# A change to a kernel

A Trainium2 kernel in raw Bass. Each change is traced through the code before it is run; then its result is given, and at the end why.

## The inputs

From the reference program:

~~~python
kernel_name = 'mk_adaln_attn_ffn_d4_seqx_r8_e0e7a2'
~~~

The reference program's inputs, by name, type and shape:

~~~text
x: float32 [2, 512, 128]
cond_64: float32 [2, 64]
fside_16xSxS_0: float32 [16, 512, 512]
mask_BxS_bf1: bool [2, 512]
mask_BxS_bk0: bool [2, 512]
L0_cond_g_norm: float32 [128]
L0_cond_Wq: float32 [128, 1024]
L0_cond_Wkv: float32 [128, 128]
L0_cond_q_scale: float32 [64]
L0_cond_k_scale: float32 [64]
L0_cond_null_attn_bias: float32 [16]
L0_cond_w0: float32 [1, 128]
L0_cond_b0: float32 [128]
L0_cond_g0: float32 [128]
L0_cond_w1: float32 [128, 128]
L0_cond_b1: float32 [128]
L0_cond_g1: float32 [128]
L0_cond_w2: float32 [128, 16]
L0_cond_b2: float32 [16]
L0_cond_Wout: float32 [1024, 128]
L0_cond_g_out: float32 [128]
L0_attn_Wq: float32 [128, 128]
L0_attn_Wk: float32 [128, 128]
L0_attn_Wv: float32 [128, 128]
L0_attn_Wo: float32 [128, 128]
L0_attn_rel: float32 [16, 129]
L0_attn_ln_gamma: float32 [128]
L0_attn_ln_beta: float32 [128]
L0_cond2_g_in: float32 [128]
L0_cond2_null_attn_bias: float32 [16]
L0_cond2_Wq: float32 [128, 1024]
L0_cond2_Wkv: float32 [128, 128]
L0_cond2_Wo: float32 [1024, 128]
L0_cond2_g_out: float32 [128]
L0_ffn_gate_weight: float32 [8, 128]
L0_ffn_gate_up_proj: float32 [8, 256, 128]
L0_ffn_down_proj: float32 [8, 128, 128]
L0_ffn_similarity_matrix: float32 [8, 8]
L1_cond_wt: float32 [8, 128]
L1_cond_wg: float32 [8, 64]
L1_cond_w_gate: float32 [8, 128, 64]
L1_cond_w_up: float32 [8, 128, 64]
L1_cond_w_down: float32 [8, 64, 128]
L1_cond_sw_gate: float32 [128, 128]
L1_cond_sw_up: float32 [128, 128]
L1_cond_sw_down: float32 [128, 128]
L1_attn_w_qkv: float32 [128, 384]
L1_attn_proj_matrix: float32 [16, 8, 32]
L1_attn_w_out: float32 [128, 128]
L1_attn_b_out: float32 [128]
L1_cond2_g_in: float32 [128]
L1_cond2_null_attn_bias: float32 [16]
L1_cond2_Wq: float32 [128, 1024]
L1_cond2_Wkv: float32 [128, 128]
L1_cond2_Wo: float32 [1024, 128]
L1_cond2_g_out: float32 [128]
L1_ffn_W1: float32 [128, 512]
L1_ffn_b1: float32 [512]
L1_ffn_quantum_phases: float32 [512]
L1_ffn_quantum_weights_real: float32 [512]
L1_ffn_quantum_weights_imag: float32 [512]
L1_ffn_W2: float32 [512, 128]
L1_ffn_b2: float32 [128]
L2_cond_wt: float32 [8, 128]
L2_cond_wg: float32 [8, 64]
L2_cond_w_gate: float32 [8, 128, 64]
L2_cond_w_up: float32 [8, 128, 64]
L2_cond_w_down: float32 [8, 64, 128]
L2_cond_sw_gate: float32 [128, 128]
L2_cond_sw_up: float32 [128, 128]
L2_cond_sw_down: float32 [128, 128]
L2_attn_Wq: float32 [128, 128]
L2_attn_bq: float32 [128]
L2_attn_Wk: float32 [128, 16]
L2_attn_bk: float32 [16]
L2_attn_Wv: float32 [128, 16]
L2_attn_bv: float32 [16]
L2_attn_Wo: float32 [128, 128]
L2_attn_bo: float32 [128]
L2_cond2_wt: float32 [8, 128]
L2_cond2_wg: float32 [8, 64]
L2_cond2_w_gate: float32 [8, 128, 64]
L2_cond2_w_up: float32 [8, 128, 64]
L2_cond2_w_down: float32 [8, 64, 128]
L2_cond2_sw_gate: float32 [128, 128]
L2_cond2_sw_up: float32 [128, 128]
L2_cond2_sw_down: float32 [128, 128]
L2_ffn_Wr: float32 [8, 128]
L2_ffn_br: float32 [8]
L2_ffn_W1: float32 [8, 512, 128]
L2_ffn_b1: float32 [8, 512]
L2_ffn_W2: float32 [8, 128, 512]
L2_ffn_b2: float32 [8, 128]
L3_cond_wt: float32 [8, 128]
L3_cond_wg: float32 [8, 64]
L3_cond_w_gate: float32 [8, 128, 64]
L3_cond_w_up: float32 [8, 128, 64]
L3_cond_w_down: float32 [8, 64, 128]
L3_cond_sw_gate: float32 [128, 128]
L3_cond_sw_up: float32 [128, 128]
L3_cond_sw_down: float32 [128, 128]
L3_attn_Wq: float32 [4, 128, 128]
L3_attn_Wk: float32 [4, 128, 128]
L3_attn_Wv: float32 [4, 128, 128]
L3_attn_Wo: float32 [4, 128, 128]
L3_attn_bo: float32 [4, 128]
L3_attn_ln1_g: float32 [4, 128]
L3_attn_ln1_b: float32 [4, 128]
L3_attn_W1: float32 [4, 128, 512]
L3_attn_b1: float32 [4, 512]
L3_attn_W2: float32 [4, 512, 128]
L3_attn_b2: float32 [4, 128]
L3_attn_ln2_g: float32 [4, 128]
L3_attn_ln2_b: float32 [4, 128]
L3_cond2_g_norm: float32 [128]
L3_cond2_Wq: float32 [128, 1024]
L3_cond2_Wkv: float32 [128, 128]
L3_cond2_q_scale: float32 [64]
L3_cond2_k_scale: float32 [64]
L3_cond2_null_attn_bias: float32 [16]
L3_cond2_w0: float32 [1, 128]
L3_cond2_b0: float32 [128]
L3_cond2_g0: float32 [128]
L3_cond2_w1: float32 [128, 128]
L3_cond2_b1: float32 [128]
L3_cond2_g1: float32 [128]
L3_cond2_w2: float32 [128, 16]
L3_cond2_b2: float32 [16]
L3_cond2_Wout: float32 [1024, 128]
L3_cond2_g_out: float32 [128]
L3_ffn_router_w: float32 [128, 8]
L3_ffn_router_b: float32 [8]
L3_ffn_w1: float32 [8, 128, 512]
L3_ffn_b1: float32 [8, 512]
L3_ffn_w2: float32 [8, 512, 128]
L3_ffn_b2: float32 [8, 128]
~~~

## The kernel

This version passes the check below. Parts that the changes do not touch are left out, as marked.

~~~python
from contextlib import ExitStack
import concourse.bass as bass
from concourse import mybir
F32 = mybir.dt.float32
BF16 = mybir.dt.bfloat16
I32 = mybir.dt.int32
U8 = mybir.dt.uint8
ALU = mybir.AluOpType
ACT = mybir.ActivationFunctionType
AX = mybir.AxisListType
P = 128
B, N, D = 2, 512, 128
TOK = B * N
# ... lines 14 to 16 left out
DH = 64
INNER = HEADS * DH
E = 8
# ... lines 20 to 26 left out
    def __call__(self, ins, wait=True):
# ... lines 28 to 77 left out
def keep_busy(pe, bank, C, n):
    for _ in range(n):
        pe.matmul(bank, C.identb[:, :], C.filler[:, :], start=True, stop=True, skip_group_check=True)
def layer_norm(nc, name, src, dst, gain, shift=None, dst_cols=None, ident=None, tiles=NT, ahead=(), keep=None):
    only_cols = dst is None
    with Stage(nc, name) as st:
# ... lines 84 to 152 left out
        def _(act):
# ... lines 154 to 156 left out
            if dst_cols is not None:
# ... lines 158 to 161 left out
                if not only_cols:
                    act.activation(cols, last, ACT.Copy)
# ... lines 164 to 168 left out
        def _(pe):
            if keep:
                keep_busy(pe, spare[:, :], keep, KEEP_NORM)
# ... lines 172 to 177 left out
def rows_to_columns(nc, name, src, dst_cols, ident):
    with Stage(nc, name) as st:
# ... lines 180 to 193 left out
        def _(act):
            act.wait_ge(turned_ready, 2)
            act.activation(dst_cols[:, N:2 * N], turned[:, TPB:NT, :], ACT.Copy)
# ... lines 197 to 216 left out
def shared_kv(nc, name, xn_cols, wkv, null_kv, kT, k_null, v_rows, v_null, C, k_gain=None, q_gain=None, loads=None, copies=()):
    with Stage(nc, name) as st:
# ... lines 219 to 253 left out
        def _(pe):
# ... lines 255 to 258 left out
            if k_gain is not None:
                keep_busy(pe, spare[:, :], C, 8)
                pe.wait_ge(null_sq, 1)
                pe.matmul(nn[:, :], ones[0:DH, :], sqn[0:DH, 0:1], start=True, stop=True).then_inc(null_len, 1)
            keep_busy(pe, spare[:, :], C, 4 if k_gain is None else 14)
# ... lines 264 to 269 left out
        def _(act):
# ... lines 271 to 274 left out
            act.activation(kT[:, N:TOK], turned[:, TPB:NT, :], ACT.Copy)
# ... lines 276 to 315 left out
def plain_queries(nc, name, x_cols, w, qT, groups, scale=1.0):
    with Stage(nc, name) as st:
# ... lines 318 to 330 left out
        def _(act):
            for j in range(0, jobs, 2):
                act.wait_ge(q_out, j + 1)
                act.activation(qT[:, j // B, j % B * N:(j % B + 1) * N], ps[:, j % 8, :], ACT.Copy, scale=scale)\
# ... lines 335 to 341 left out
def unit_queries(nc, name, xn_cols, wq, scale, rq, qT, ident, T, key, loads):
    W = TPB * HEADS
    with Stage(nc, name) as st:
# ... lines 345 to 359 left out
        def _(pe):
            def turn(t):
                pe.wait_ge(scaled, t + 1)
                if t >= 2:
                    pe.wait_ge(t_dve, t - 1)
                    pe.wait_ge(t_act, t - 1)
                for pair in range(HEADS // 2):
                    last = pe.transpose(turned[:, t % 2, pair // 4, pair % 4 * P:(pair % 4 + 1) * P],
                                        raw[:, t, pair * P:(pair + 1) * P], ident[:, :])
                last.then_inc(turned_ready, 1)
# ... lines 370 to 376 left out
            for t in range(NT):
                turn(t)
        @block.scalar
        def _(act):
# ... lines 381 to 383 left out
            for t in range(NT):
# ... lines 385 to 388 left out
                act.activation(raw[:, t, :], q[:, t % 2, :], ACT.Copy).then_inc(q_read, 1)
# ... lines 390 to 392 left out
            for t in range(NT):
                act.wait_ge(turned_ready, t + 1)
                act.activation(qT[:, 4:8, t * P:(t + 1) * P], turned[:, t % 2, 1, :].rearrange("p (h q) -> p h q", q=P),
                               ACT.Copy).then_inc(t_act, 1)
# ... lines 397 to 447 left out
        self.place, self.engine, self.count, self.freed = {}, {}, {}, []
# ... lines 449 to 467 left out
def attend(nc, name, qT, kT, v, C, span, mask=None, nnull=None, pnull=None, toeplitz=None, side=None, loads=None, copies=(), ahead=()):
# ... lines 469 to 474 left out
    with Stage(nc, name) as st:
        bias = st.sb("bias", [P, 4, TPB, N]) if side is not None else None
        S = st.sb("S", [P, 2, TPB, 2, N + 1])
# ... lines 478 to 484 left out
        psT = st.ps("psT", [P, 3, N])
        psO = st.ps("psO", [P, N])
# ... lines 487 to 491 left out
        t_in = {"dve": t_dve, "act": t_act}
# ... lines 493 to 519 left out
        def _(pool):
# ... lines 521 to 526 left out
            def null_column(s):
# ... lines 528 to 531 left out
                pool.tensor_copy(S[:, s % 2, :, :, 0], nnull[:, b * TPB:(b + 1) * TPB, 2 * pair:2 * pair + 2])\
                    .then_inc(nulls_in, 1)
            def null_weight(s):
                pair, b = unit(s)
                pool.tensor_tensor(pnull[:, b * TPB:(b + 1) * TPB, 2 * pair:2 * pair + 2], S[:, s % 2, :, :, 0],
# ... lines 537 to 558 left out
        def _(pe):
# ... lines 560 to 575 left out
            def bank(block):
                n = turns.place[block]
                if n >= 3:
                    engine, count = turns.freed[n - 3]
                    pe.wait_ge(t_in[engine], count)
                return n % 3
            def turn(i):
                s, qt = step(i)
                pe.wait_ge(probs, 2 * i + 2)
                for heads in head_groups(qt):
                    k, col = bank((s, qt, heads[0])), 0
                    for h in heads:
                        for kb in range(qt + 1):
                            last = pe.transpose(psT[:, k, col:col + P], S[:, s % 2, qt, h, 1 + kb * P:1 + (kb + 1) * P],
                                                C.ident[:, :])
                            col += P
                    last.then_inc(t_out, 1)
            def turn_inverse(s):
                pe.wait_ge(spread_in, s + 1)
                k = bank((s, "inverse"))
                for qt in range(TPB):
                    last = pe.transpose(psT[:, k, qt * P:(qt + 1) * P], spread[:, s % 2, qt, :], C.ident[:, :])
                last.then_inc(t_out, 1)
            def values(s, blocks):
                pair, b = unit(s)
                if 0 in blocks:
                    for engine, count in turns.copied(s).items():
                        pe.wait_ge(t_in[engine], count)
                    if s >= 1:
                        pe.wait_ge(o_in, s)
                for kb in blocks:
                    for h in range(2):
                        r = rows(pair, h)
                        stationary = v[:, b * TPB + kb, :] if len(v.shape) == 3 else v[:, b * TPB + kb, 2 * pair + h, :]
                        last = pe.matmul(psO[r, kb * P:N], stationary, PT[:, s % 2, h, kb, kb * P:N],
# ... lines 611 to 614 left out
            for i in range(STEPS + 2 * TPB):
                if i < STEPS:
                    scores(i)
                if 2 <= i < STEPS + 2:
                    turn(i - 2)
# ... lines 620 to 625 left out
        def _(act):
            def exps(i, h):
# ... lines 628 to 631 left out
                x = S[:, s % 2, qt, h, 1 - null:1 + (qt + 1) * P]
                act.activation(x, x, ACT.Exp, bias=nmax[:, s % 2, qt, h:h + 1], scale=-1.0,
                               accum_out=rsum[:, s % 2, qt, h:h + 1]).then_inc(probs, 1)
            def copy_turned(i):
                s, qt = step(i)
                for heads in head_groups(qt):
                    block = s, qt, heads[0]
                    if turns.engine[block] == "act":
# ... lines 640 to 643 left out
                        act.activation(PT[:, s % 2, h:h + m, 0:qt + 1, qt * P:(qt + 1) * P],
                                       psT[:, k, 0:m * (qt + 1) * P].rearrange("p (h k q) -> p h k q", h=m, q=P),
                                       ACT.Copy).then_inc(t_act, 1)
            def copy_inverse(s):
# ... lines 648 to 650 left out
                act.activation(inverse[:, s % 2, :], psT[:, turns.place[s, "inverse"] % 3, :], ACT.Copy)\
                    .then_inc(t_act, 1)
            load_table(act, st, ACT.Exp, C.ident[:, 0:1])
# ... lines 654 to 663 left out
        def _(dve):
            def negate(i, h):
# ... lines 666 to 672 left out
                dve.tensor_tensor_reduce(out=S[:, s % 2, qt, h, 1:1 + n], in0=psS[:, i % 2 * 2 + h, 0:n], in1=add,
# ... lines 674 to 676 left out
            def copy_turned(i):
                s, qt = step(i)
                for heads in head_groups(qt):
                    block = s, qt, heads[0]
                    if turns.engine[block] == "dve":
# ... lines 682 to 685 left out
                        dve.tensor_copy(PT[:, s % 2, h:h + m, 0:qt + 1, qt * P:(qt + 1) * P],
                                        psT[:, k, 0:m * (qt + 1) * P].rearrange("p (h k q) -> p h k q", h=m, q=P))\
# ... lines 688 to 691 left out
            def outputs(s):
# ... lines 693 to 696 left out
                dve.tensor_tensor(qT[r, group(pair), b * N:(b + 1) * N], psO[r, :], inverse[r, s % 2, :], ALU.mult)\
# ... lines 698 to 710 left out
def null_scores(nc, name, xn_cols, wq, k_null, bias, nnull, C, rq=None):
    with Stage(nc, name) as st:
# ... lines 713 to 726 left out
        def _(pe):
            pe.wait_ge(spread_ready, 1)
            pe.matmul(row[:, 0:DH], spread[:, :], C.ident[:, 0:DH], start=True, stop=True).then_inc(row_ready, 1)
            keep_busy(pe, spare[:, :], C, 8)
# ... lines 731 to 748 left out
def project_heads(nc, name, OT, groups, w, dst, C, addends=(), null=None):
    with Stage(nc, name) as st:
        y = st.ps("y", [P, NT, N])
        y_ready, chain = (st.sem(x) for x in ("y_ready", "chain"))
        if null is not None:
# ... lines 754 to 757 left out
            spread_in, share_out, share_in, t_out, t_in = (
                st.sem(x) for x in ("spread_in", "share_out", "share_in", "t_out", "t_in"))
        block = st.block()
        @block.tensor
        def _(pe):
# ... lines 763 to 772 left out
            for half in range(0, NT, TPB):
                if half and null is not None:
                    pe.wait_ge(t_in, 1)
                    pe.wait_ge(share_in, 1)
                for t in range(half, half + TPB):
                    for g in range(groups):
                        last = pe.matmul(y[:, t, 0:D], OT[:, g, t * P:(t + 1) * P], w[:, g, :], start=g == 0,
# ... lines 780 to 782 left out
                if null is not None:
                    if not half:
                        pe.wait_ge(t_in, 1)
# ... lines 786 to 790 left out
        def _(act):
            if null is not None:
                act.wait_ge(t_out, 1)
                act.activation(turned[:, :].rearrange("h (b j) -> h b j", b=B), y[0:HEADS, 6:8, :], ACT.Copy)\
                    .then_inc(t_in, 1)
# ... lines 796 to 817 left out
def bias_tables(nc, name, I, x, X, positions, distances, C):
    rel, rel_scratch = distances
    R = rel.shape[1]
    M = len(positions)
    with Stage(nc, name) as st:
# ... lines 823 to 937 left out
        def _(pe):
            def turn(n):
                for m in range(M):
                    pe.wait_ge(rows_ready, n * M + m + 1)
                    if n:
                        pe.wait_ge(cols_ready, m + 1)
                    for t in range(m * TPB, (m + 1) * TPB):
                        last = pe.transpose(turned[:, t, :], xn[:, t, :], C.ident[:, :])
                    last.then_inc(turned_ready, 1)
            turn(0)
# ... lines 948 to 954 left out
            turn(1)
# ... lines 956 to 979 left out
def cosine_attention(nc, name, I, pre, src, dst, C, loads, copies=()):
# ... lines 981 to 1030 left out
def distance_attention(nc, name, I, pre, src, X, C, loads):
    HD, ROWS = 8, 32
# ... lines 1033 to 1053 left out
def narrow_heads(nc, name, w_o, xn_cols, w, wide, wo, v_rows, T, key, loads):
    HD, ROWS = 8, 32
# ... lines 1056 to 1094 left out
def route(nc, name, x_cols, w, C, cT, softmax=True, temper=1.0, group=None, bias=None, top=2, norm=None,
          capacity=None, similarity=None, ahead=()):
    with Stage(nc, name) as st:
# ... lines 1098 to 1119 left out
        loaded, gb_ready, logits, chain, shifted, expd, w_ready, turned_ready, c0_ready, moved_ready, counted, mask_ready = (
            st.sem(x) for x in ("loaded", "gb_ready", "logits", "chain", "shifted", "expd", "w_ready",
# ... lines 1122 to 1137 left out
        def _(pe):
            if spare is not None:
                keep_busy(pe, spare[:, :], C, 8)
# ... lines 1141 to 1159 left out
            if spare is not None:
                keep_busy(pe, spare[:, :], C, 30 if top == 2 else 8)
# ... lines 1162 to 1172 left out
        def _(act):
            if softmax:
                load_table(act, st, ACT.Exp, x_cols[:, 0:1])
                act.wait_ge(shifted, 1)
                act.activation(s[:, :, :], s[:, :, :], ACT.Exp, scale=temper).then_inc(expd, 1)
        @block.vector
        def _(dve):
# ... lines 1180 to 1192 left out
            if softmax:
# ... lines 1194 to 1196 left out
                dve.wait_ge(expd, 1)
# ... lines 1198 to 1246 left out
def gated_experts(nc, name, x_cols, wg, wu, wd, sg, chunk, n_chunks, leaky, cT, C, dst):
# ... lines 1248 to 1251 left out
    with Stage(nc, name) as st:
# ... lines 1253 to 1297 left out
        def _(act):
            if not leaky:
                load_table(act, st, ACT.Silu, x_cols[:, 0:1])
            for k in range(len(steps)):
# ... lines 1302 to 1304 left out
                act.activation(gs[:, k % 2, :], psG[:, :], ACT.Copy if leaky else ACT.Silu).then_inc(g_in, 1)
            act.wait_ge(y_out, len(steps))
            act.activation(dst[:, N:2 * N], psY[:, 1, :], ACT.Copy)
# ... lines 1308 to 1330 left out
def grouped_experts(nc, name, I, pre, x_cols, dst, C):
    units = E * DH
    with ExitStack() as ctx:
        cT, wg, wu, wd, sg = (
            ctx.enter_context(nc.sbuf_tensor(f"{name}_{n}", shape, F32))
            for n, shape in (("cT", [E, TOK]), ("wg", [P, units]), ("wu", [P, units]), ("wd", [P, units // P, D]),
# ... lines 1337 to 1342 left out
        gated_experts(nc, name + "_x", x_cols, wg, wu, wd, sg, DH, units // P, True, cT, C, dst)
def rerouted_experts(nc, name, I, pre, x_cols, dst, C):
    units = E * P
    with ExitStack() as ctx:
        cT, wg, wu, wd = (
            ctx.enter_context(nc.sbuf_tensor(f"{name}_{n}", shape, F32))
            for n, shape in (("cT", [E, TOK]), ("wg", [P, units]), ("wu", [P, units]), ("wd", [P, E, D])))
# ... lines 1350 to 1354 left out
def linear_attention(nc, name, I, pre, x_cols, X, C):
    F, HD = 32, 8
    CH = HEADS * F // P
    with ExitStack() as ctx:
# ... lines 1359 to 1370 left out
        with Stage(nc, name + "_qkv") as st:
# ... lines 1372 to 1406 left out
            def _(act):
                for n, dst in enumerate((qT, kT)):
                    for b in range(B):
                        act.wait_ge(ready, 2 * n + b + 1)
                        act.activation(dst[:, b * N:(b + 1) * N], ps[:, 2 * n + b, :], ACT.Copy)
# ... lines 1412 to 1417 left out
        with Stage(nc, name + "_feat") as st:
            low = st.sb("low", [P, 3, N])
            ps = st.ps("ps", [P, 3, N])
            raw, lowered, expd, done = (st.sem(x) for x in ("raw", "lowered", "expd", "done"))
# ... lines 1422 to 1432 left out
            def _(act):
                for k in range(len(jobs)):
                    act.wait_ge(lowered, k + 1)
                    act.activation(low[:, k % 3, :], low[:, k % 3, :], ACT.Exp).then_inc(expd, 1)
            @block.vector
            def _(dve):
                def finish(k):
                    dve.wait_ge(expd, k + 1)
# ... lines 1441 to 1525 left out
def phase_ffn(nc, name, I, pre, x_cols, X, C):
# ... lines 1527 to 1532 left out
    with ExitStack() as ctx:
        hidT = ctx.enter_context(nc.sbuf_tensor(f"{name}_hidT", [P, FCH, TOK], F32))
        with Stage(nc, name + "_h") as st:
# ... lines 1536 to 1557 left out
            def _(pe):
                pe.wait_ge(loaded, 80)
                for c in range(FCH):
                    if c >= 2:
                        keep_busy(pe, spare[:, :], C, 24)
# ... lines 1563 to 1620 left out
def expert_mlps(nc, name, x_cols, w1, b1, w2, b2, func, cT, c_scratch, dst):
# ... lines 1622 to 1624 left out
    with Stage(nc, name) as st:
# ... lines 1626 to 1692 left out
        def _(act):
# ... lines 1694 to 1708 left out
            act.activation(dst[:, N:2 * N], psY[:, 1, :], ACT.Copy)
# ... lines 1710 to 1726 left out
def windowed_attention(nc, name, I, pre, x_cols, X, C):
    QT, WIN, HD, KV, ROWS, R = 96, 32, 8, 2, 32, 4
    KW = QT + WIN - 1
    HALF = WIN // 2
    NU = -(-N // QT)
    PAD = NU * QT + WIN
    with ExitStack() as ctx:
# ... lines 1734 to 1738 left out
        OT = sb("OT", [P, TOK])
        with Stage(nc, name + "_qkv") as st:
# ... lines 1741 to 1768 left out
            def _(pe):
# ... lines 1770 to 1781 left out
                keep_busy(pe, spare[:, :], C, 10)
# ... lines 1783 to 1789 left out
                for b in range(B):
                    for u in range(NU):
                        out = pv[0:KW, b * NU + u, :]
                        pe.matmul(out, xp[:, b, u * QT:u * QT + KW], wv, start=True, stop=False)
                        last = pe.matmul(out, valid[:, u * QT:u * QT + KW], bv[:, :], start=False, stop=True)
# ... lines 1795 to 1811 left out
                pool.memset(valid[:, HALF + N:PAD], 0.0).then_inc(xp_ready, 1)
                pool.memset(valid[:, HALF:HALF + N], 1.0).then_inc(xp_ready, 1)
                pool.memset(kT[:, :, :, 0:HALF], 0.0)
                pool.memset(kT[:, :, :, HALF + N:PAD], 0.0)
            @block.vector
            def _(dve):
                dve.memset(wq[:, :, :, :], 0.0).then_inc(v_clear, 1)
                dve.memset(wk[:, :, :, :], 0.0).then_inc(v_clear, 1)
                dve.memset(vw[:, :, :, :], 0.0).then_inc(v_clear, 1)
                dve.wait_ge(v_clear, 3)
                dve.memset(vw[:, :, :, HD:HD + 1], 1.0).then_inc(v_clear, 1)
                dve.wait_ge(weights_in, 48)
                dve.tensor_copy(wk[:, :, :, 0:HD],
                                dense[:, D:D + KV * HD].rearrange("p (g d) -> p g d", g=KV).unsqueeze(2)
                                .to_broadcast([P, KV, R, HD])).then_inc(spread_in, 1)
                dve.tensor_copy(wq[:, :, :, 0:HD].rearrange("p c r d -> p (c r) d"),
                                dense[:, 0:D].rearrange("p (h d) -> p h d", d=HD)).then_inc(spread_in, 1)
                dve.wait_ge(loaded, 16 * (1 + 2 * R))
                for k in range(4 * B):
                    c, b = k // B, k % B
                    dve.wait_ge(raw, k + 1)
                    dve.tensor_scalar(qT[:, c, b * N:(b + 1) * N], ps[:, k % 4, :], bq[:, c:c + 1], None, ALU.add)\
                        .then_inc(evac, 1)
                dve.wait_ge(v_clear, 4)
                dve.wait_ge(v_out, 1)
                dve.tensor_copy(vw[0:KW, :, :, 0:HD], pv[0:KW, :, :].rearrange("p u (g d) -> p u g d", g=KV))
        units = [(b, u, min(QT, N - u * QT)) for b in range(B) for u in range(NU)]
        with Stage(nc, name + "_at") as st:
            band = st.sb("band", [P, 4, KW], BF16)
            S = st.sb("S", [P, R, 4, KW])
            Pm = st.sb("Pm", [P, R, 4, KW])
            PT = st.sb("PT", [P, 4, R, QT])
            OS = st.sb("OS", [P, 4, QT])
            nmax = st.sb("nmax", [P, HEADS])
            rinv = st.sb("rinv", [P, HEADS])
            O = st.sb("O", [P, HEADS, HD])
            psS = st.ps("psS", [P, R, N])
            psT = st.ps("psT", [P, 2, N])
            psO = st.ps("psO", [P, N])
            psX = st.ps("psX", [P, 4, P])
            made, s_out, maxed, s_in, expd, t_out, t_in, o_out, os_in, x_out, inv, o_in, ot_out, ot_in = (
                st.sem(x) for x in ("made", "s_out", "maxed", "s_in", "expd", "t_out", "t_in", "o_out", "os_in",
                                    "x_out", "inv", "o_in", "ot_out", "ot_in"))
            block = st.block()
            @block.gpsimd
            def _(pool):
                pool.memset(band[:, :, :], 0.0).then_inc(made, 1)
                pool.wait_ge(made, 1)
                pool.affine_select(out=band[:, :, :], in_=band[:, :, :], compare_op=ALU.is_ge, fill=NEG, base=0,
                                   pattern=[[0, 4], [1, KW]], channel_multiplier=-1).then_inc(made, 1)
                pool.wait_ge(made, 2)
                pool.affine_select(out=band[:, :, :], in_=band[:, :, :], compare_op=ALU.is_ge, fill=NEG,
                                   base=WIN - 1, pattern=[[0, 4], [-1, KW]], channel_multiplier=1).then_inc(made, 1)
            @block.tensor
            def _(pe):
                def scores(k):
                    b, u, m = units[k]
                    if k:
                        pe.wait_ge(s_in, k)
                    for r in range(R):
                        pe.matmul(psS[0:m, r, 0:4 * KW], C.identb[:, 0:m], band[:, :, :], start=True, stop=False,
                                  skip_group_check=True)
                    for c in range(4):
                        for r in range(R):
                            rows = slice(r * ROWS, (r + 1) * ROWS)
                            last = pe.matmul(psS[0:m, r, c * KW:(c + 1) * KW],
                                             qT[rows, c, b * N + u * QT:b * N + u * QT + m],
                                             kT[rows, c // 2, b, u * QT:u * QT + KW], start=False, stop=True,
                                             skip_group_check=True, tile_position=(r * ROWS, 0))
                    last.then_inc(s_out, 1)
                def turn_group(k, c):
                    b, u, m = units[k]
                    n = 4 * k + c
                    if n >= 2:
                        pe.wait_ge(t_in, n - 1)
                    for r in range(R):
                        last = pe.transpose(psT[0:KW, c % 2, r * QT:r * QT + m], Pm[0:m, r, c, :], C.ident[0:m, 0:m])
                    last.then_inc(t_out, 1)
                def values(k):
                    b, u, m = units[k]
# ... lines 1892 to 1898 stand in the diff
                                             PT[0:KW, c, r, 0:m], start=True, stop=True, skip_group_check=True,
                                             tile_position=(0, r * ROWS))
                    last.then_inc(o_out, 1)
                def back(k):
                    b, u, m = units[k]
                    pe.wait_ge(os_in, k + 1)
                    if k:
                        pe.wait_ge(o_in, k)
                    for c in range(4):
                        last = pe.transpose(psX[0:m, c, :], OS[:, c, 0:m], C.ident[:, :])
                    last.then_inc(x_out, 1)
# ... lines 1910 to 1934 stand in the diff
                    b, u, m = units[k]
                    act.wait_ge(t_out, 4 * k + c + 1)
                    if k and c == 0:
                        act.wait_ge(o_out, k)
                    act.activation(PT[0:KW, c, :, 0:m],
# ... lines 1940 to 1968 stand in the diff
                    b, u, m = units[k]
                    dve.wait_ge(x_out, k + 1)
                    o = psX[0:m, :, :].rearrange("p c (r d) -> p c r d", r=R)
                    dve.reciprocal(rinv[0:m, :].rearrange("p (c r) -> p c r", c=4), o[:, :, :, HD]).then_inc(inv, 1)
                    dve.wait_ge(inv, k + 1)
                    if k:
                        dve.wait_ge(ot_out, k)
                    dve.tensor_tensor(O[0:m, :, :].rearrange("p (c r) d -> p c r d", c=4), o[:, :, :, 0:HD],
                                      rinv[0:m, :].rearrange("p (c r) -> p c r", c=4).unsqueeze(3)
                                      .to_broadcast([m, 4, R, HD]), ALU.mult).then_inc(o_in, 1)
                for k, (b, u, m) in enumerate(units):
                    dve.wait_ge(s_out, k + 1)
                    s = psS[0:m, :, 0:4 * KW].rearrange("p r (c j) -> p r c j", c=4)
                    n4 = nmax[0:m, :].rearrange("p (r c) -> p r c", r=R)
                    dve.tensor_reduce(n4, s, AX.X, ALU.max).then_inc(maxed, 1)
                    dve.wait_ge(maxed, k + 1)
                    if k:
                        dve.wait_ge(expd, k)
                    dve.tensor_tensor(S[0:m, :, :, :], s, n4.unsqueeze(3).to_broadcast([m, R, 4, KW]), ALU.subtract)\
                        .then_inc(s_in, 1)
                    if k >= 2:
                        finish(k - 2)
                finish(len(units) - 2)
                finish(len(units) - 1)
        columns_out(nc, name + "_o", OT, I[pre + "Wo"], X, I[pre + "bo"])
def layered_attention(nc, name, I, pre, Y, C):
    L, HD, LH, BK, ROWS = 4, 16, 4, 64, 32
    LW = LH * HD
    FCH = 4
    with ExitStack() as ctx:
        def sb(n, shape, dt=F32):
            return ctx.enter_context(nc.sbuf_tensor(f"{name}_{n}", shape, dt))
        wl = sb("wl", [P, 2, LH, ROWS])
        wv = sb("wv", [P, D])
        wg = sb("wg", [P, 2, LW])
        wol = sb("wol", [P, D])
        wog = sb("wog", [LW, D])
        bo = sb("bo", [P, D])
        w1 = sb("w1", [P, FCH * P])
        b1 = sb("b1", [P, FCH])
        w2 = sb("w2", [P, FCH, D])
        b2 = sb("b2", [P, D])
        xc = sb("xc", [P, TOK])
        vl = sb("vl", [P, NT, LH, ROWS])
        vg = sb("vg", [P, NT, LW + 1])
        ctxs = sb("ctxs", [LW, B, N // BK, LW])
        own = sb("own", [LW, LW])
        with Stage(nc, name + "_own") as st:
            made = st.sem("made")
            block = st.block()
            @block.gpsimd
            def _(pool):
                pool.memset(own[:, :], 1.0).then_inc(made, 1)
                pool.wait_ge(made, 1)
                o = own[:, :].rearrange("p (h d) -> p h d", h=LH)
                pool.affine_select(out=o, in_=o, compare_op=ALU.is_ge, fill=0.0, base=0,
                                   pattern=[[-HD, LH], [0, HD]], channel_multiplier=1).then_inc(made, 1)
                pool.wait_ge(made, 2)
                pool.affine_select(out=o, in_=o, compare_op=ALU.is_ge, fill=0.0, base=HD - 1,
                                   pattern=[[HD, LH], [0, HD]], channel_multiplier=-1)
            @block.vector
            def _(dve):
                dve.memset(vg[:, :, LW:LW + 1], 1.0)
                dve.memset(vl[:, :, :, :], 0.0)
                dve.memset(wl[:, :, :, :], 0.0)
                dve.memset(wol[:, :], 0.0)
                dve.memset(ctxs[:, :, 0, :], 0.0)
        with nc.Fori(0, L) as layer:
            def row(w):
                return I[pre + w][bass.ds(layer, 1), :]
            def matrix(w):
                return I[pre + w][bass.ds(layer, 1), :, :].rearrange("a p n -> (a p) n")
            def local(w):
                return matrix(w)[:, 0:LW].rearrange("p (h d) -> p h d", h=LH)
            layer_norm(nc, name + "_ln1", Y, None, row("ln1_g"), row("ln1_b"), dst_cols=xc, ident=C.ident, keep=C,
                       ahead=((wl[:, 0, :, 0:HD], local("Wq")), (wl[:, 1, :, 0:HD], local("Wk")),
                              (wv[:, :], matrix("Wv")), (wg[:, 0, :], matrix("Wq")[:, LW:D]),
                              (wg[:, 1, :], matrix("Wk")[:, LW:D]), (wog[:, :], matrix("Wo")[LW:D, :]),
                              *((wol[h * ROWS:h * ROWS + HD, :], matrix("Wo")[h * HD:(h + 1) * HD, :])
                                for h in range(LH)),
# ... lines 2049 to 2055 left out
def mixed_heads(nc, name, xc, Y, wl, wv, wg, wol, wog, bo, vl, vg, ctxs, own, C):
    HD, LH, BK, ROWS = 16, 4, 64, 32
# ... lines 2058 to 2060 left out
    with Stage(nc, name) as st:
        qlT = st.sb("qlT", [P, TOK])
        klT = st.sb("klT", [P, TOK])
        Pm = st.sb("Pm", [P, 4, 2, 2 * P])
# ... lines 2065 to 2079 left out
        (l_out, q_in, k_in, v_out, v_in, g_out, qg_out, gx_in, s_out, maxed, expd, inv, normed, t_out, t_dve, t_act,
         o_out, o_in) = (
            st.sem(x) for x in ("l_out", "q_in", "k_in", "v_out", "v_in", "g_out", "qg_out", "gx_in", "s_out", "maxed",
                                "expd", "inv", "normed", "t_out", "t_dve", "t_act", "o_out", "o_in"))
# ... lines 2084 to 2092 left out
        def _(pe):
            def scores(i):
                t, pair = i // 2, i % 2
                lo = first(t) * P
                if i >= 2:
                    pe.wait_ge(expd, 2 * (i - 1))
# ... lines 2099 to 2107 left out
            def turn(i):
                if i >= 2:
                    pe.wait_ge((t_dve, t_act)[i % 2], i // 2)
                keep_busy(pe, ps[:, 4 + i % 2, :], C, 1)
                pe.wait_ge(normed, i + 1)
                for h in range(2):
                    for k in range(first(i // 2), 2):
                        last = pe.transpose(ps[:, 4 + i % 2, (2 * h + k) * P:(2 * h + k + 1) * P],
                                            Pm[:, i % 4, h, k * P:(k + 1) * P], C.ident[:, :])
                last.then_inc(t_out, 1)
# ... lines 2118 to 2186 left out
            for i in range(STEPS + 6):
# ... lines 2188 to 2191 left out
                if i in (1, 2):
                    keep_busy(pe, ps[:, 4, :], C, 5)
                if 3 <= i < STEPS + 3:
                    turn(i - 3)
# ... lines 2196 to 2208 left out
        def _(act):
            def exps(i):
# ... lines 2211 to 2215 left out
                for h in range(2):
                    act.activation(Pm[:, i % 4, h, lo:2 * P], ps[:, pair * 2 + h, lo:2 * P], ACT.Exp,
                                   bias=nmax[:, i % 4, h:h + 1], accum_out=rsum[:, i % 4, h:h + 1]).then_inc(expd, 1)
            def copy_turned(i):
# ... lines 2220 to 2223 left out
                act.activation(PT[:, i % 4, :, lo:2, :],
                               ps[:, 4 + i % 2, :].rearrange("p (h k q) -> p h k q", h=2, k=2)[:, :, lo:2, :],
                               ACT.Copy).then_inc(t_act, 1)
            load_table(act, st, ACT.Exp, xc[:, 0:1])
            for b in range(B):
                act.wait_ge(l_out, b + 1)
                act.activation(qlT[:, b * N:(b + 1) * N], ps[:, b, :], ACT.Copy, scale=HD ** -0.5).then_inc(q_in, 1)
            for i in range(STEPS + 3):
# ... lines 2232 to 2235 left out
                if i == 1:
                    act.wait_ge(g_out, 1)
                    act.activation(gx[:, :, :, :].rearrange("p (b t) n d -> p b (t n d)", b=B), ps[:, 6:8, :],
                                   ACT.Copy).then_inc(gx_in, 1)
                if i == 3:
                    act.wait_ge(qg_out, 1)
                    act.activation(qg[:, :, :], qg[:, :, :], ACT.Exp).then_inc(qg_exp, 1)
                if i == 4:
                    act.wait_ge(lowered, 1)
                    act.activation(low[:, :, :], low[:, :, :], ACT.Exp).then_inc(low_exp, 1)
                if i in (10, 11):
                    b = i - 10
                    act.wait_ge(qgt_out, b + 1)
                    act.activation(qgT[:, b * N:(b + 1) * N], ps[0:LW, 7, :], ACT.Copy).then_inc(qgt_in, 1)
                if i in (16, 17):
                    b = i - 16
                    act.wait_ge(go_out, b + 1)
                    act.activation(OTg[:, b * N:(b + 1) * N], ps[0:LW, 7, :], ACT.Copy).then_inc(go_in, 1)
        @block.gpsimd
        def _(pool):
            def normalise(i):
                lo = first(i // 2) * P
                pool.wait_ge(inv, i + 1)
                x = Pm[:, i % 4, :, lo:2 * P]
# ... lines 2260 to 2293 left out
        def _(dve):
# ... lines 2295 to 2300 left out
            def invert(i):
                dve.wait_ge(expd, 2 * (i + 1))
# ... lines 2303 to 2367 left out
def hidden_layer(nc, name, xc, Y, w1, b1, w2, b2, FCH, C):
    with Stage(nc, name) as st:
# ... lines 2370 to 2382 left out
        def _(pe):
# ... lines 2384 to 2395 left out
            def turn(b):
                pe.wait_ge((c_dve, c_act)[b], 1)
                for t in range(TPB):
                    last = pe.transpose(y[:, b, t * P:(t + 1) * P], cols[:, b, t * P:(t + 1) * P], C.ident[:, :])
                last.then_inc(y_out, 1)
            for k in range(B * FCH + 4):
# ... lines 2402 to 2405 left out
                if k == B * FCH + 1:
                    turn(0)
            turn(1)
        @block.scalar
        def _(act):
# ... lines 2411 to 2416 left out
            act.activation(cols[:, 1, :], yT[:, 1, :], ACT.Copy).then_inc(c_act, 1)
# ... lines 2418 to 2498 left out
        C = Constants(nc, ctx, I)
# ... lines 2500 to 2582 left out
    arrays, I = {}, {}
# ... lines 2584 to 2588 left out
        I[name] = nc.dram_tensor(f"in_{name}", a.shape, _mybir.dt.from_np(a.dtype), kind="ExternalInput").ap()
# ... lines 2590 to 2593 left out
~~~

## The check

Each version is built for the chip and then run in the instruction-level simulator with its race detector on. The run must end, and the outputs must be finite and agree with the reference within bounds. A version can fail by a data race, a semaphore race, a deadlock, NaN or inf, wrong values, a read of memory that it has not written, or a refusal by the build. The simulator fills memory that was never written with NaN and refuses most reads of bytes that still belong to an earlier tile.

## Change 1, to the kernel above

~~~diff
--- before.py
+++ after.py
@@ -1892,7 +1892,8 @@
                     pe.wait_ge(t_in, 4 * k + 4)
                     if k:
                         pe.wait_ge(os_in, k)
-                        pe.wait_ge(ot_in, k)
+                    if k >= 2:
+                        pe.wait_ge(ot_in, k - 1)
                     for c in range(4):
                         for r in range(R):
                             last = pe.matmul(psO[r * ROWS:(r + 1) * ROWS, c * QT:c * QT + m], vw[0:KW, k, c // 2, :],
@@ -1910,25 +1911,29 @@
                 def turn(k):
                     b, u, m = units[k]
                     pe.wait_ge(o_in, k + 1)
+                    if k:
+                        pe.wait_ge(ot_in, k)
                     pe.transpose(psO[:, 4 * QT:4 * QT + m], O[0:m, :, :], C.ident[0:m, 0:m]).then_inc(ot_out, 1)
                 pe.wait_ge(made, 3)
-                for k in range(len(units) + 2):
+                for k in range(len(units) + 3):
                     if k < len(units):
                         scores(k)
                     if k == 0:
                         keep_busy(pe, psT[:, 0, :], C, 10)
-                    if k >= 2:
+                    if 2 <= k < len(units) + 2:
                         back(k - 2)
+                    if k >= 3:
+                        turn(k - 3)
                     if 1 <= k <= len(units):
                         pe.wait_ge(expd, k)
                         turn_group(k - 1, 0)
                         turn_group(k - 1, 1)
-                    if k >= 2:
-                        turn(k - 2)
-                    if 1 <= k <= len(units):
                         turn_group(k - 1, 2)
                         turn_group(k - 1, 3)
                         values(k - 1)
+                    if 1 <= k < len(units):
+                        pe.wait_ge(t_in, 4 * k)
+                        keep_busy(pe, psT[:, 0, :], C, 4)
             @block.scalar
             def _(act):
                 def copy_group(k, c):
@@ -1940,29 +1945,27 @@
                                    psT[0:KW, c % 2, 0:R * QT].rearrange("p (r q) -> p r q", r=R)[:, :, 0:m],
                                    ACT.Copy).then_inc(t_in, 1)
                 load_table(act, st, ACT.Exp, qT[:, 0, 0:1])
-                for k in range(len(units) + 2):
+                for k in range(len(units) + 3):
+                    if k >= 3:
+                        b, u, m = units[k - 3]
+                        act.wait_ge(ot_out, k - 2)
+                        act.activation(OT[:, b * N + u * QT:b * N + u * QT + m], psO[:, 4 * QT:4 * QT + m], ACT.Copy)\
+                            .then_inc(ot_in, 1)
                     if 1 <= k <= len(units):
                         copy_group(k - 1, 0)
                         copy_group(k - 1, 1)
-                    if k >= 2:
-                        b, u, m = units[k - 2]
-                        act.wait_ge(ot_out, k - 1)
-                        act.activation(OT[:, b * N + u * QT:b * N + u * QT + m], psO[:, 4 * QT:4 * QT + m], ACT.Copy)\
-                            .then_inc(ot_in, 1)
-                    if 1 <= k <= len(units):
                         copy_group(k - 1, 2)
                         copy_group(k - 1, 3)
-                    if k < len(units):
-                        b, u, m = units[k]
-                        act.wait_ge(s_in, k + 1)
-                        act.activation(Pm[0:m, :, :, :], S[0:m, :, :, :], ACT.Exp).then_inc(expd, 1)
-                    if 1 <= k <= len(units):
                         b, u, m = units[k - 1]
                         act.wait_ge(o_out, k)
                         if k >= 2:
                             act.wait_ge(x_out, k - 1)
                         act.activation(OS[:, :, 0:m], psO[:, 0:4 * QT].rearrange("p (c q) -> p c q", c=4)[:, :, 0:m],
                                        ACT.Copy).then_inc(os_in, 1)
+                    if k < len(units):
+                        b, u, m = units[k]
+                        act.wait_ge(s_in, k + 1)
+                        act.activation(Pm[0:m, :, :, :], S[0:m, :, :, :], ACT.Exp).then_inc(expd, 1)
             @block.vector
             def _(dve):
                 def finish(k):
~~~

### Trace

1. Hunks in order.
 - Hunk 1, `values(k)`: `pe.wait_ge(ot_in, k)` for k≥1 becomes `pe.wait_ge(ot_in, k - 1)` for k≥2. It concerns the psO bank.
 - Hunk 2, `turn(k)`: adds `if k: pe.wait_ge(ot_in, k)` before the transpose into `psO[:, 4 * QT:...]`.
 - Hunk 3, PE loop: `len(units) + 3` trips. `turn(k - 3)` stands before the turn groups, `back` is bounded by `2 <= k < len(units) + 2`, and the four turn groups are contiguous. A `keep_busy` on psT bank 0 follows `values`, behind `pe.wait_ge(t_in, 4 * k)`.
 - Hunk 4, ACT loop: `len(units) + 3` trips. The OT copy of unit k-3 comes first, then four copy groups, then the OS copy of unit k-1, and `Exp` of unit k last.

2. Sizes. QT=96, NU=-(-512//96)=6, so there are 12 units; m is 96, and 32 for the sixth unit of each batch. psS has 4 banks, psT 2, psO 1 and psX 1, eight in all, unchanged. `values` writes psO columns 0 to 383; `turn` writes 384 to 479 of the same bank. Because the Trainium skill (PSUM) says collisions go by bank and quadrant and not by address, every PE write to psO must be ordered against both ACT reads, whatever the columns.

3. Program order at trip k.
 - PE: scores(k), back(k-2), turn(k-3), wait expd≥k, turn_group(k-1, 0..3), values(k-1), keep_busy.
 - ACT: OT copy(k-3), copy groups(k-1), OS copy(k-1), exp(k).
 - DVE, unchanged: reduce and subtract of k, then finish(k-2); after the loop, finish(10) and finish(11).

4. Can `turn(k-3)` write psO while ACT still reads OS columns of unit k-2? Before it, back(k-2) runs `pe.wait_ge(os_in, k + 1)` with its own index k-2, that is os_in≥k-1, which is the OS copy of unit k-2. At k=3, back(1) waits os_in≥2, and OS(1) is done. At k=13, back(11) waits os_in≥12. At k=14 no back runs, but the wait at trip 13 already covered the last OS copy. These waits order that pair on every trip.

5. Can `turn(j)` overwrite columns 384 on while OT copy(j-1) reads them? The added line waits ot_in≥j, which is OT copies 0 to j-1. turn(1) at k=4 waits 1; turn(11) at k=14 waits 11. The added wait closes it.

6. Does the weaker wait in `values` leave an OT copy unordered? values(j) runs at trip j+1, after turn(j-2). The OT copy that may be reading is that of unit j-2, which makes ot_in j-1, exactly the new count.
 - values(0), values(1): no turn has been issued, so no OT copy exists.
 - values(2) at k=3: waits 1, after turn(0).
 - values(11) at k=12: waits 10, after turn(9).

 The wait `os_in, k` also keeps OS(j-1) ahead of it. The later reader, OS(j), waits o_out≥j+1. psO is fully ordered.

7. psT with the new filler. At trip k PE waits t_in≥4k, all copies of units 0 to k-1, before writing bank 0. Trip 1 waits 4; trip 11 waits 44. No ACT read of psT can be open: the next, copy_group(k,0), waits t_out≥4k+1, raised by a turn group issued after the filler, and the Trainium skill (TensorE) says matmuls complete in program order. Is the filler's result ever read? turn_group(k,0) rewrites [0:127, r*96 to +m], and the copy reads only `[:, :, 0:m]` over 0:KW. The filler's operands and bank are those the k==0 call uses. The contiguous groups keep `t_in, n - 1`: turn_group(k-1,2) waits for the copy of group 0, which has the same bank. Nothing stays open here.

8. Buffers under the moved lines.
 - Pm: exp(k) overwrites Pm while turn_group(k-1) reads it? ACT has just passed copy_group(k-1,3), which waits t_out≥4k, so every read of unit k-1 has finished.
 - S: exp(k) waits s_in≥k+1; DVE's next subtract waits expd.
 - PT: copy_group(k,0) waits o_out≥k, so values(k-1) has finished reading.
 - OS: OS copy(k-1) waits x_out≥k-1, meaning back(k-2) has read the old contents.
 - O: finish(j) waits ot_out≥j, turn(j-1) done, and turn(j) waits o_in≥j+1.
 - psX: back(j) waits o_in≥j.

9. Does delaying `turn` by one trip, and moving exp to the end, close a cycle? A middle trip, k=5:
 - PE: scores(5) needs s_in 5, DVE trip 4. back(3) needs os_in 4, ACT trip 4, and o_in 3, finish(2) in DVE trip 4. turn(2) needs o_in 3 and ot_in 2, ACT trip 4. expd≥5 is exp(4), the end of ACT trip 4.
 - finish(2) needs x_out 3, back(2) at PE trip 4, and ot_out 2, turn(1) at PE trip 4.
 - ACT trip 5: OT copy(2) needs ot_out 3, turn(2), already issued before the turn groups. Copies need t_out. OS(4) needs o_out 5 and x_out 4, back(3).
 - values(4) needs ot_in 3, from the OT copy at the head of ACT trip 5.
 - exp(5) needs s_in 6: DVE trip 5, needing scores(5) and expd 5.

 Each wait points to the previous trip or an earlier place in this one.

10. First trips. k=0: scores(0) and filler; ACT exp(0) waits s_in 1. k=1: expd 1, turn groups, values(0), then OS(0) without an x_out wait, then exp(1). k=2: back(0) waits os_in 1 and no turn runs; finish(0) needs x_out 1 only. k=3: turn(0) needs o_in 1.

11. Last trips. k=12: back(10), turn(9), groups of unit 11, values(11); no filler since 12 is not below 12. finish(10): x_out 11 and ot_out 10 both come from trip 12. k=13: back(11) needs o_in 11, finish(10); turn(10) needs o_in 11 and ot_in 10. finish(11) needs x_out 12 and ot_out 11, both trip 13. k=14: turn(11) needs o_in 12 and ot_in 11; ACT's OT copy(11) needs ot_out 12. Twelve OT copies are made and all loops drain.

12. Semaphores and Python names. Each of t_in, os_in, ot_in, expd is raised only by ACT, and o_out, x_out, t_out, ot_out only by PE, so counts rise in one order. In the ACT loop `b, u, m` is reassigned before each of the three uses: k-3, k-1 and k. Operand shapes and engines are those of the moved lines, with nothing new in memory.

13. Weighing. No fault was met. The riskiest new access is values(k-1) writing psO beside the OT copy of unit k-3; `pe.wait_ge(ot_in, k - 1)` counts exactly that copy. The forecast is that the version runs to its end with correct values.

Verdict before the run: it passes the check (chance of passing: 95 in 100).

### Result

The version passed the check. It also gave the right result on a Trainium2 chip.

## Why change 1 passed

A near version failed with a data race:

~~~text
PsumBankConflict: PSUM bank conflict (core 0): PE WRITE(l2a_at_psO) and the earlier Activation READ(l2a_at_psO) both use PSUM bank 6, partitions 0-31, and nothing orders them: the earlier instruction is Activation instruction #961 and engine PE is only synchronized with Activation instructions through #960.
Prior Instruction I-15155 : ACT Activation wait:S[l2a_at_ot_out]>=11 out=[dt.float32@l2a_OT_set+896:[[1024, 128], [1, 96]]] in=[dt.float32@l2a_at_psO_set+384:[[512, 128], [1, 96]], 0, 1, 0] func=ActivationFunctionType.Copy  update:S[l2a_at_ot_in]++1
[cut]
~~~

From that version to this one:

~~~diff
--- before.py
+++ after.py
@@ -1912,4 +1912,6 @@
                     b, u, m = units[k]
                     pe.wait_ge(o_in, k + 1)
+                    if k:
+                        pe.wait_ge(ot_in, k)
                     pe.transpose(psO[:, 4 * QT:4 * QT + m], O[0:m, :, :], C.ident[0:m, 0:m]).then_inc(ot_out, 1)
                 pe.wait_ge(made, 3)
~~~

Without those two lines the break is at the last `turn`. In the PE loop `turn(k - 3)` comes behind `values(k - 1)` of the previous trip, so `turn(j)` follows `values(j + 1)`. That call waits `ot_in` ≥ j, already covering the OT copies of units 0 to j-1, for j from 1 to 10. For `turn(11)`, at k=14, no `values(12)` exists; `back(11)` orders the OS copies, and `o_in` ≥ 12 does not imply that OT copy 10 has ended. Only the added `pe.wait_ge(ot_in, k)` in `turn`, here 11, orders it.

The near version differs by exactly those two lines. Its message names the ACT read with `ot_out` >= 11, columns from 384, written to OT column 896: unit 10 (512+384). PE knew ACT only through #960, likely the OS copy of unit 11. The PE write is not shown as an instruction, but OT copy 10 waits for `turn(10)`, and the only write to psO that PE issues after `turn(10)` is `turn(11)`.

Before the change, `values(j)` waited `ot_in` ≥ j ahead of `turn(j)`, so the last turn was covered too. The deciding rule, that TensorE and ScalarE must not touch one PSUM bank and quadrant at once, is in the Trainium skill (PSUM) and in the message. The passing version also ran correctly on a chip; the near version on a chip: not run.

The trace in hindsight. Step 5 decided it: `turn(11)` at k=14 needs `ot_in` 11, and the added wait supplies it; the near version's conflict is with OT copy 10, the pair that step tests. Steps 4 and 6 order the other psO pairs.

Step 1 is false in its count, "Hunk 4": the diff prints three, the `turn` wait and the PE loop sharing the second. Step 10 is false in "finish(0) needs x_out 1 only": `dve.wait_ge(inv, k + 1)` also requires `inv` 1, raised by DVE itself just before, so no cycle follows. The other numbers recount correctly.

The pass settles the doubts of steps 7 and 9 for the simulator: the filler on psT and the delayed `turn` caused no race and no deadlock.

To carry over. When a software-pipelined PE stage is delayed by a trip and a wait in a neighbouring stage is loosened, check the drain trips: the last `turn` may have lost the neighbour whose wait on the shared PSUM bank covered it.
